# A change to a kernel

A Trainium2 kernel in Tile. Each change is traced through the code before it is run; then its result is given, and at the end why.

## The inputs

The reference program's inputs, by name, type and shape:

~~~text
L0_attn_hidden_states: float32 [1, 2048, 512]
L0_attn_q_w: float32 [512, 512]
L0_attn_q_b: float32 [512]
L0_attn_k_w: float32 [512, 512]
L0_attn_k_b: float32 [512]
L0_attn_v_w: float32 [512, 512]
L0_attn_v_b: float32 [512]
L0_attn_o_w: float32 [512, 512]
L0_attn_o_b: float32 [512]
L0_ffn_sw1: float32 [256, 512]
L0_ffn_swg: float32 [256, 512]
L0_ffn_sw2: float32 [512, 256]
L0_ffn_rw1: float32 [16, 256, 128]
L0_ffn_rwg: float32 [16, 256, 128]
L0_ffn_rw2: float32 [16, 128, 256]
L0_ffn_Wg: float32 [16, 512]
L0_ffn_Wdown: float32 [128, 512]
L0_ffn_Wup: float32 [512, 128]
L0_ffn_biases: float32 [16]
L1_attn_w_qkv: float32 [512, 1536]
L1_attn_w_out: float32 [512, 512]
L1_attn_q_gamma: float32 [32]
L1_attn_k_gamma: float32 [32]
L1_ffn_w_router: float32 [512]
L1_ffn_wq: float32 [512, 2048]
L1_ffn_bq: float32 [2048]
L1_ffn_wk: float32 [512, 1024]
L1_ffn_bk: float32 [1024]
L1_ffn_wv: float32 [512, 1024]
L1_ffn_bv: float32 [1024]
L1_ffn_wo: float32 [2048, 512]
L1_ffn_w_gate: float32 [512, 2048]
L1_ffn_w_up: float32 [512, 2048]
L1_ffn_w_down: float32 [2048, 512]
L1_ffn_ln1_w: float32 [512]
L1_ffn_ln2_w: float32 [512]
~~~

## The kernel

This version passes the check below. Parts that the changes do not touch are left out, as marked.

~~~python
import math
from contextlib import ExitStack
from itertools import chain
import numpy as np
import concourse.bass as bass
import concourse.tile as tile
from concourse import mybir
from concourse._compat import with_exitstack
from concourse.masks import make_block_diagonal, make_identity
F32 = mybir.dt.float32
BF16 = mybir.dt.bfloat16
AF = mybir.ActivationFunctionType
ALU = mybir.AluOpType
AX = mybir.AxisListType
PSUM = bass.MemoryType.PSUM
P = 128
T = 2048
NT = T // P
D = 512
NC = D // P
HEADS, HD = 16, 32
TB = 512
NTB = T // TB
E, TOPK, LAT, HID = 16, 8, 128, 256
WIN = 1024
NWB = WIN // P + 1
K2 = T // 8
NH2, NKV2, HD2 = 16, 8, 128
INTER = 2048
NEG = -1e30
LOW = -3e38
@with_exitstack
def two_layer_kernel(ctx: ExitStack, tc: tile.TileContext, a: dict, out: bass.AP):
    nc = tc.nc
    V, S, G, PE = nc.vector, nc.scalar, nc.gpsimd, nc.tensor
    cpool = ctx.enter_context(tc.tile_pool(name="consts", bufs=1))
    keep = ctx.enter_context(tc.tile_pool(name="keep", bufs=1))
    def const(shape, name, pool=cpool, dtype=F32):
        return pool.tile(shape, dtype, tag=name, name=name)
# ... lines 40 to 55 left out
    def load(eng, dst, src):
        eng.dma_start(out=dst, in_=src)
    def layernorm_stats(pool, dst, src, name):
        st = pool.tile([P, 6], F32, tag="bnst", name=name)
        V.bn_stats(out=st, in_=src)
        V.bn_aggr(out=dst, in_=st)
    def rsqrt_into(dst, var, eps, scale=1.0):
        S.activation(dst, var, AF.Sqrt, bias=eps, scale=scale)
        V.reciprocal(dst, dst)
    def normed(first, xr, pool):
        n = len(xr)
        mean = mv2[:, first : first + n, 0]
        rs = pool.tile([P, 4], F32, tag="rs2", name=f"rs2_{first}")
        sb = pool.tile([P, 2, 4], F32, tag="sb2", name=f"sb2_{first}")
# ... lines 70 to 72 left out
        for i, xt in enumerate(xr):
            t = first + i
            rows = slice(t * P, (t + 1) * P)
            xn = pool.tile([P, D], F32, tag="xn2", name=f"xn2_{t}")
            V.tensor_scalar(xn, xt, mv2[:, t, 0:1], rs[:, i : i + 1], ALU.subtract, ALU.mult)
            load(nc.sync, xn_d[rows, :], xn)
            sj = pool.tile([P, D], F32, tag="sj", name=f"sj_{t}", bufs=1)
# ... lines 80 to 86 left out
    def transpose4(pool, src_of, dst, name, copy, tag="tr"):
        tp = pool.tile([P, NC, P], F32, tag=tag, name=name)
        for c in range(NC):
            PE.transpose(tp[:, c, :], src_of(c), ident)
        copy(dst, tp)
    def vcopy(o, i):
        V.tensor_copy(o, i)
    def scopy(o, i):
        S.copy(o, i)
    wq_in = ExitStack()
    wq_pool = wq_in.enter_context(tc.tile_pool(name="wqp", bufs=1, side="right"))
# ... lines 98 to 100 left out
    with ExitStack() as l0:
        xp = xp_in.enter_context(tc.tile_pool(name="xp", bufs=1, side="right"))
        w0 = l0.enter_context(tc.tile_pool(name="w0", bufs=1))
        def weight(name, shape, src, pool=w0):
            t = const(shape, name, pool)
            load(nc.sync, t, src)
            return t
# ... lines 108 to 113 left out
        with ExitStack() as p1:
            w1 = p1.enter_context(tc.tile_pool(name="w1", bufs=1))
            wk1 = p1.enter_context(tc.tile_pool(name="wk1", bufs=2))
            ps_kv = p1.enter_context(tc.tile_pool(name="ps_kv", bufs=1, space=PSUM))
            ps1 = p1.enter_context(tc.tile_pool(name="ps1", bufs=2, space=PSUM))
            kc = "(c p) o -> p c o"
            x = {}
            def load_x(t):
                x[t] = wk1.tile([P, D], F32, tag="x", name=f"x_{t}", bufs=8)
                load(nc.sync, x[t], a["x"][t * P : (t + 1) * P, :])
# ... lines 124 to 154 left out
            def stats(lo, hi):
                for t in range(lo, hi):
                    layernorm_stats(wk1, mv[:, t, :], x[t], f"st_{t}")
                rsqrt_into(rstd[:, lo:hi], mv[:, lo:hi, 1], eps5)
            stats(0, 1)
            stats(1, 4)
            def gates(b):
                parts = ps1.tile([P, TB], F32, tag="mm", name=f"pgp_{b}")
# ... lines 163 to 167 left out
                gp = wk1.tile([P, TB], F32, tag="gp", name=f"gp_{b}", bufs=1)
                scopy(gp, parts)
                pg = ps1.tile([P, 4, E], F32, tag="tr", name=f"pg_{b}")
# ... lines 171 to 175 left out
            def ranked(b):
# ... lines 177 to 179 left out
                sc = wk1.tile([P, 4, E], F32, tag="sc", name=f"sc_{b}", bufs=1)
                V.tensor_tensor(sc, pr, rb.unsqueeze(1).to_broadcast([P, 4, E]), ALU.add)
                for i in range(4):
                    other = sc[:, i, :].unsqueeze(1).to_broadcast([P, E, E])
                    own = sc[:, i, :].unsqueeze(2).to_broadcast([P, E, E])
                    gt = wk1.tile([P, E, E], F32, tag="gt", name=f"gt_{b}_{i}")
                    eq = wk1.tile([P, E, E], F32, tag="eq", name=f"eq_{b}_{i}")
# ... lines 187 to 191 left out
            gx = [ps_kv.tile([P, D], F32, tag=f"gx{g}", name=f"gx{g}") for g in range(NC)]
            def gathered(t, kk, xn):
                for g in range(NC):
                    PE.matmul(
                        gx[g], kk[:, g * P : (g + 1) * P], xn, start=t == 0, stop=t == NT - 1
                    )
            before = None
            for t in range(NT):
# ... lines 200 to 225 left out
                xn = wk1.tile([P, D], F32, tag="xn", name=f"xn_{t}", bufs=3)
# ... lines 227 to 234 left out
                pk = ps1.tile([P, D], F32, tag="mm", name=f"pk_{t}")
                for c in range(NC):
                    PE.matmul(pk, xt[:, c, :], k_wT[:, c, :], start=c == 0, stop=c == NC - 1)
                kk = wk1.tile([P, D], F32, tag="kk", name=f"kk_{t}")
                V.tensor_tensor(kk, pk, kb, ALU.add)
                ke = wk1.tile([P, D], F32, tag="ke", name=f"ke_{t}")
# ... lines 241 to 244 left out
                if before is not None:
                    gathered(*before)
                before = t, kk, xn
                if t % 4 == 3 and t < NT - 1:
                    gates(t // 4)
                    ranked(t // 4)
            gathered(*before)
            gs = []
            for g in range(NC):
                gs.append(wk1.tile([P, D], F32, tag="gs", name=f"gs_{g}", bufs=4))
                (vcopy if g % 2 else scopy)(gs[g], gx[g])
            gates(NTB - 1)
            def turned_g(g):
                gT = wk1.tile([P, NC, P], F32, tag="ke", name=f"gT_{g}")
                transpose4(
                    ps1, lambda c: gs[g][:, c * P : (c + 1) * P], gT, f"trg_{g}",
                    scopy,
                )
                return gT
            gT = turned_g(0)
            for g in range(NC):
                cols = slice(g * P, (g + 1) * P)
                this, gT = gT, turned_g(g + 1) if g < NC - 1 else None
                kv = ps1.tile([P, P + 1], F32, tag="mm", name=f"kv_{g}")
# ... lines 269 to 273 left out
                ks = wk1.tile([P, 1], F32, tag="ks", name=f"ks_{g}")
# ... lines 275 to 279 left out
        with ExitStack() as p3:
            wk = p3.enter_context(tc.tile_pool(name="wk3", bufs=2, reuse_waits="tile"))
            ps_acc = p3.enter_context(
                tc.tile_pool(name="ps_acc", bufs=1, space=PSUM, reuse_waits="tile")
            )
            ps = p3.enter_context(tc.tile_pool(name="ps3", bufs=7, space=PSUM, reuse_waits="tile"))
            def mm(name):
                return ps.tile([P, TB], F32, tag="mm", name=name)
            def glu(pa, pg, dst, name):
                r = wk.tile([P, TB], F32, tag="r", name=f"r_{name}")
                S.activation(r, pg, AF.Relu)
                S.activation(r, r, AF.Square)
                V.tensor_tensor(dst, pa, r, ALU.mult)
            class Head:
                def __init__(self, b):
                    self.b = b
                    self.atT = wk.tile([P, NC, TB], F32, tag="atT", name=f"atT_{b}")
                    self.sh = wk.tile([P, 2, TB], F32, tag="sh", name=f"sh_{b}")
                def projected(self, g):
# ... lines 299 to 305 left out
                    qe = wk.tile([P, TB], F32, tag="qe", name=f"qe_{b}_{g}")
                    V.tensor_scalar(qe, pq, q_b[:, g : g + 1], 0.0, ALU.add, ALU.min)
                    qr = wk.tile([P, TB], F32, tag="qr", name=f"qr_{b}_{g}")
                    S.activation(qr, pq, AF.Relu, bias=q_b[:, g : g + 1])
# ... lines 310 to 312 left out
                def divided(self, g, qe, qr):
                    b = self.b
                    pz = mm(f"pz_{b}_{g}")
                    PE.matmul(pz, bdz[:, g, :], qe, start=True, stop=True)
                    V.tensor_scalar_add(qr, pz, 1e-6)
                    V.reciprocal(qr, qr)
                    V.tensor_tensor(self.atT[:, g, :], qe, qr, ALU.mult)
                def latent(self):
                    b = self.b
                    pl = mm(f"pl_{b}")
                    for c in range(NC):
                        PE.matmul(
                            pl, WdT[:, c, :], xnT[b][:, c, :], start=c == 0, stop=c == NC - 1
                        )
                    self.xl = wk.tile([P, TB], F32, tag="xl", name=f"xl_{b}")
                    scopy(self.xl, pl)
                def shared(self, j):
                    b = self.b
                    hb = slice(j * P, (j + 1) * P)
                    pa, pg = mm(f"sa_{b}_{j}"), mm(f"sg_{b}_{j}")
                    for wT, pp in ((swgT, pg), (sw1T, pa)):
                        for c in range(NC):
                            PE.matmul(
                                pp, wT[:, c, hb], xnT[b][:, c, :],
                                start=c == 0, stop=c == NC - 1,
                            )
                    glu(pa, pg, self.sh[:, j, :], f"s{b}_{j}")
                def steps(self):
                    last = self.projected(0)
                    yield
                    self.latent()
                    yield
                    for g in range(1, NC):
                        this = self.projected(g)
                        yield
                        self.divided(*last)
                        last = this
                        if g < NC - 1:
                            self.shared(g - 1)
                        yield
                    self.divided(*last)
                    yield
            def expert_weights():
# ... lines 356 to 361 left out
                for q in range(NTB):
# ... lines 363 to 367 left out
                    ws = wk.tile([E, TB], F32, tag="xw", name=f"ws_{q}", bufs=3)
                    scopy(ws, wp)
                    load(nc.sync, w_d[:, q * TB : (q + 1) * TB], ws)
            def folded():
                for g in range(NC):
                    pb = mm(f"pb_{g}")
                    PE.transpose(pb[:, 0:P], bd[:, g, :], ident)
                    scopy(bd[:, g, :], pb[:, 0:P])
                for g in range(NC):
                    pw = mm(f"pw_{g}")
                    PE.matmul(pw, bd[:, g, :], o_wT[:, g, :], start=True, stop=True)
                    scopy(o_wT[:, g, :], pw)
# ... lines 380 to 388 left out
            for b in range(NTB):
# ... lines 390 to 393 left out
                acc = ps_acc.tile([P, TB], F32, tag="acc", name=f"acc_{b}")
                late = []
                def gathered(behind):
                    while len(late) > behind:
                        e, j, h = late.pop(0)
                        PE.matmul(
                            acc, rw2T[:, j, e, :], h,
                            start=e == 0 and j == 0, stop=e == E - 1 and j == 1,
                        )
                for e in range(E):
                    xw = wk.tile([P, TB], F32, tag="xw", name=f"xw_{b}_{e}", bufs=3)
# ... lines 405 to 408 left out
                    for j in range(2):
# ... lines 410 to 414 left out
                        h = wk.tile([P, TB], F32, tag="h", name=f"h_{b}_{e}_{j}", bufs=4)
                        glu(pa, pg, h, f"e{b}_{e}_{j}")
                        late.append((e, j, h))
                        gathered(2)
                    if e >= 4 or b == 0:
                        next(steps, None)
                gathered(0)
                accT = wk.tile([P, TB], F32, tag="accT", name=f"accT_{b}", bufs=1)
                scopy(accT, acc)
                if b == NTB - 1:
                    xp_in.close()
                    def pool(name, bufs):
                        return p4.enter_context(
                            tc.tile_pool(name=name, bufs=bufs, side="right", reuse_waits="tile")
                        )
                    w4, xq, xt4 = pool("w4", 1), pool("xq", 3), pool("xt4", 3)
                    xnq = {}
                    def load_xn(t):
                        xnq[t] = xq.tile([P, D], F32, tag="xn", name=f"xnq_{t}")
                        load(nc.sync, xnq[t], xn_d[t * P : (t + 1) * P, :])
                    def turned(t, pool, tag):
                        xn = xnq.pop(t)
                        if t + 2 < NT:
                            load_xn(t + 2)
                        xnt = xt4.tile([P, NC, P], F32, tag="xnt", name=f"xnt_{t}")
                        transpose4(
                            pool, lambda c: xn[:, c * P : (c + 1) * P], xnt, f"tr2_{t}", scopy, tag
                        )
                        return xnt
# ... lines 444 to 451 left out
                for i in range(TB // P):
                    t = b * (TB // P) + i
                    xr.append(wk.tile([P, D], F32, tag="xr", name=f"xr_{t}", bufs=4))
                    load(nc.sync, xr[i], res_d[t * P : (t + 1) * P, :])
                for i in range(TB // P):
                    t = b * (TB // P) + i
                    tok = slice(i * P, (i + 1) * P)
                    if t == NT - 1:
                        xnt = turned(0, ps, "mm")
                    po = mm(f"po_{b}_{i}")
                    for g in range(NC):
                        PE.matmul(po, atT[:, g, tok], o_wT[:, g, :], start=g == 0, stop=False)
                    for j in range(2):
                        PE.matmul(po, sh[:, j, tok], sw2T[:, j, :], start=False, stop=False)
                    PE.matmul(po, accT[:, tok], WuT, start=False, stop=True)
                    V.tensor_tensor(xr[i], po, xr[i], ALU.add)
                    layernorm_stats(wk, mv2[:, t, :], xr[i], f"st2_{t}")
                    if b == NTB - 1:
# ... lines 470 to 472 left out
    l1 = ctx.enter_context(tc.tile_pool(name="l1", bufs=1, reuse_waits="tile"))
# ... lines 474 to 502 left out
    qkv = ctx.enter_context(tc.tile_pool(name="qkv", bufs=1, reuse_waits="tile"))
# ... lines 504 to 513 left out
    def maxima(i, ps_a):
        nb = min(i + 1, NWB)
        kb0 = i + 1 - nb
        nch = -(-nb // 4)
        mx, nm, pn = mxs[i % 2], nms[i % 2], parts[i % 2]
        for g in range(NC):
            lo = 0
            for c in range(nch):
                w = nb // nch + (c < nb % nch)
                ks = slice((kb0 + lo) * P, (kb0 + lo + w) * P)
                edge = nb == NWB and c == 0
                last = c == nch - 1
                pS = ps_a.tile([P, 4, 4 * P], F32, tag="a", name=f"pa_{i}_{g}_{c}")
                for h in range(4):
                    r = slice(h * HD, (h + 1) * HD)
                    PE.matmul(
                        pS[:, h, : w * P], qT[r, g, i * P : (i + 1) * P], kT[r, g, ks],
                        start=True, stop=not (edge or last),
                    )
                for h in range(4):
                    if edge:
                        PE.matmul(pS[:, h, 0:P], ident_b, mask_b[:, 0, :], start=False, stop=True)
                    if last:
                        PE.matmul(
                            pS[:, h, (w - 1) * P : w * P], ident_b, mask_b[:, 2, :],
# ... lines 539 to 548 left out
        def turn(pool, tag):
            tn = pool.tile([P, NC, P], BF16, tag=tag, name=f"tn_{i}")
            for g in range(NC):
                PE.transpose(tn[:, g, :], pn[:, g].rearrange("p h d -> p (h d)"), ident_b)
            scopy(negT[:, :, i * P : (i + 1) * P], tn)
        yield turn
    class Steps:
        def __init__(self, ps_a):
            self.ps_a, self.pool, self.tag, self.rate = ps_a, None, None, 0.0
            self.steps, self.now, self.owed, self.done, self.turn = iter(()), -1, 0.0, 0, None
        def place(self, pool, tag, rate):
            self.pool, self.tag, self.rate = pool, tag, rate
        def some(self, below=NT, weight=1.0):
            self.owed += self.rate * weight
            while self.owed >= 1.0 - 1e-6:
                if not self.one(below):
                    self.owed = 0.0
                else:
                    self.owed -= 1.0
# ... lines 568 to 583 left out
        def turned(self):
            if self.turn is not None:
                self.turn(self.pool, self.tag)
                self.turn = None
        def rest(self):
            while self.one():
                pass
    def rows_of(j):
        return bass.IndirectOffsetOnAxis(ap=idx[:, j : j + 1], axis=0)
    def gather(dst, src, j):
        G.indirect_dma_start(out=dst, out_offset=None, in_=src[:, :], in_offset=rows_of(j))
    tight = dict(space=PSUM, reuse_waits="tile")
    NSTEPS = sum(NC * -(-min(i + 1, NWB) // 4) for i in range(NT))
    pa_in = ExitStack()
    ps_a = pa_in.enter_context(tc.tile_pool(name="ps_a", bufs=1, **tight))
    early = Steps(ps_a)
    with p4:
        wka, r5, wk = pool("wka", 2), pool("r5", 1), pool("wk4", 2)
        ps = p4.enter_context(tc.tile_pool(name="ps4", bufs=3, **tight))
        ps_t = p4.enter_context(tc.tile_pool(name="ps_t4", bufs=1, **tight))
# ... lines 604 to 606 left out
        HH = HD // 2
# ... lines 608 to 620 left out
        def normed_qk(t, pp):
            qk = wk.tile([P, 2, HEADS, HD], F32, tag="qk", name=f"qk_{t}")
            t1 = wka.tile([P, 2, HEADS, HD], F32, tag="t1", name=f"t1_{t}")
            rr = wka.tile([P, 2, HEADS], F32, tag="rr", name=f"rr_{t}")
# ... lines 625 to 637 left out
            t2 = wka.tile([P, 2, HEADS, HD], F32, tag="t2", name=f"t2_{t}")
# ... lines 639 to 646 left out
        def turned_qk(t, qk, j):
            dst, cp = ((qT, scopy), (kT, vcopy))[j]
            transpose4(
                ps_t, lambda g: qk[:, j, 4 * g : 4 * g + 4, :].rearrange("p h d -> p (h d)"),
                dst[:, :, t * P : (t + 1) * P], f"trqk_{t}_{j}", cp,
            )
        def routing():
# ... lines 654 to 670 left out
            def small(name, n=NT, dtype=F32):
                return const([P, n], name, r5, dtype)
            STEPS = (512, 4, 1)
# ... lines 674 to 692 left out
            def read(src, name):
                dst = wk.tile(src.shape, F32, tag="read", name=name)
                scopy(dst, src)
                return dst
            def largest(m, first, name):
                load(nc.sync, row_d, m)
                row = r5.tile([P, NT * P], F32, tag="row", name=f"row_{name}")
# ... lines 700 to 704 left out
                for k, step in enumerate(STEPS):
                    thr = wk.tile([P, 1], F32, tag="thr", name=f"thr_{name}{k}")
                    V.tensor_tensor(thr, steps[:, k : k + 1], base, ALU.add)
                    ge = r5.tile([P, NT * P], BF16, tag="ge", name=f"ge_{name}{k}")
                    cnt = wk.tile([P, 1], F32, tag="cnt", name=f"cnt_{name}{k}")
# ... lines 710 to 713 left out
                    pc = ps_t.tile([P, 1], F32, tag="tr", name=f"pc_{name}{k}")
# ... lines 715 to 717 left out
                return base
            th = yield from largest(hi, -32768, "h")
            low, above = small("low"), small("above")
            G.tensor_scalar(low, hi, th, None, ALU.is_equal)
            G.tensor_tensor(low, low, lo, ALU.mult)
            G.tensor_scalar(above, hi, th, 1e6, ALU.is_gt, ALU.mult)
            G.tensor_tensor(low, above, low, ALU.add)
            tl = yield from largest(low, 1, "l")
            same, inc, turn = small("same"), small("inc"), small("turn")
            G.tensor_scalar(above, low, tl, None, ALU.is_gt)
            G.tensor_scalar(same, low, tl, None, ALU.is_equal)
            def in_front(which, more, name):
# ... lines 730 to 739 left out
                pl = ps_t.tile([P, NT], F32, tag="tr", name=name)
# ... lines 741 to 750 left out
            while n >= 1:
                G.tensor_tensor(total[:, 0:n], total[:, 0:n], total[:, n : 2 * n], ALU.add)
                n //= 2
            pe = yield from in_front(same, total[:, 0:1], "ties")
            sel = small("sel")
            G.tensor_scalar(sel, pe, K2 - 0.5, None, ALU.is_lt)
            G.tensor_tensor(sel, sel, same, ALU.mult)
            G.tensor_tensor(sel, sel, above, ALU.add)
            pl = yield from in_front(sel, None, "place")
            pos = const([P, NT, 3], "pos", r5)
            G.tensor_scalar_add(pos[:, :, 1], tokc[:, :, 0], float(K2))
# ... lines 762 to 765 left out
            for n in range(4):
                place = wka.tile([P, 2 * HEADS], mybir.dt.int32, tag="rr", name=f"place_{n}")
# ... lines 768 to 774 left out
                for _ in range(4):
                    yield
            while len(gathering) < 1:
                yield
            lists = xt4.tile([P, 4, 2, 2], F32, tag="xnt", name="lists")
# ... lines 780 to 783 left out
            G.tensor_tensor(listed, lists[:, 0], lists[:, 2], ALU.add)
            while len(gathering) < 2:
                yield
            tok = xt4.tile([P, 2], F32, tag="xnt", name="tok")
            G.tensor_copy(tok, listed[:, :, 0])
            G.tensor_copy(idx, tok)
            for j in range(2):
                gather(xs[:, j, :], xn_d, j)
                gather(rope2[:, j, :], a["rope2"], j)
            while len(gathering) < 3:
                yield
            nil = xt4.tile([P, 1], F32, tag="xnt", name="nil")
# ... lines 796 to 801 left out
        for t in range(NT):
            pp = []
            for j in range(3):
                pj = ps.tile([P, D], F32, tag="pj", name=f"p{j}_{t}")
# ... lines 806 to 824 left out
            vt = wk.tile([P, D], F32, tag="vt", name=f"vt_{t}")
# ... lines 826 to 832 left out
        for _ in route:
            pass
    wq_in.close()
    with ExitStack() as p5:
        f5 = p5.enter_context(tc.tile_pool(name="f5", bufs=1, side="right", reuse_waits="tile"))
        fw = p5.enter_context(tc.tile_pool(name="fw", bufs=5, side="right", reuse_waits="tile"))
        wk = p5.enter_context(tc.tile_pool(name="wk6", bufs=2, side="right", reuse_waits="tile"))
        ps = p5.enter_context(tc.tile_pool(name="ps6", bufs=4, **tight))
        late = early
        late.place(ps, "mm", (NSTEPS - late.done) / 182.0)
        def stream(src, name):
            t = fw.tile([P, NC, D], F32, tag="fw", name=name)
            load(nc.sync, t, src.rearrange("(c p) o -> p c o", p=P))
            return t
# ... lines 847 to 852 left out
        def rms_norm_T(src, which, name):
            hT = wk.tile([P, NC, K2], F32, tag="hT", name=f"hT_{name}", bufs=1)
            for j in range(2):
                ss = wk.tile([P, 1], F32, tag="ss", name=f"ss_{name}_{j}")
                h = wk.tile([P, D], F32, tag="qv", name=f"hn_{name}_{j}", bufs=1)
# ... lines 858 to 860 left out
                tp = ps.tile([P, NC, P], F32, tag="mm", name=f"trh_{name}_{j}")
# ... lines 862 to 868 left out
        def project(hT, wt, j, bias, dst, name):
            pj = ps.tile([P, D], F32, tag="mm", name=name)
            for c in range(NC):
                PE.matmul(
                    pj, hT[:, c, j * P : (j + 1) * P], wt[:, c, :], start=c == 0, stop=c == NC - 1
                )
                if c % 2:
                    late.some(weight=1.7)
            V.tensor_tensor(dst, pj, bias, ALU.add)
        hT = rms_norm_T(xs, 0, "a")
        NHC = D // HD2
        HH2 = HD2 // 2
        def rope_project(w_in, b_in, ch, dst, name):
            cs = slice(ch * D, (ch + 1) * D)
            wt = stream(w_in[:, cs], f"{name}w_{ch}")
            bt = wk.tile([P, D], F32, tag="bt", name=f"{name}b_{ch}")
            load(nc.sync, bt, b_in[cs].partition_broadcast(P))
            for j in range(2):
                qv = wk.tile([P, NHC, HD2], F32, tag="qv", name=f"{name}v_{ch}_{j}", bufs=1)
                project(hT, wt, j, bt, qv.rearrange("p h d -> p (h d)"), f"{name}p_{ch}_{j}")
                cos = rope2[:, j, 0:HH2].unsqueeze(1)
                sin = rope2[:, j, HH2:P].unsqueeze(1)
                r1 = wk.tile([P, NHC, HD2], F32, tag="r1", name=f"{name}r1_{ch}_{j}", bufs=2)
                r2 = wk.tile([P, NHC, HD2], F32, tag="r2", name=f"{name}r2_{ch}_{j}", bufs=1)
                half = [P, NHC, HH2]
                lo, hi = slice(0, HH2), slice(HH2, HD2)
                for s in (lo, hi):
                    G.tensor_tensor(r1[:, :, s], qv[:, :, s], cos.to_broadcast(half), ALU.mult)
                G.tensor_tensor(r2[:, :, lo], qv[:, :, hi], sin.to_broadcast(half), ALU.mult)
                G.tensor_tensor(r2[:, :, hi], qv[:, :, lo], sin.to_broadcast(half), ALU.mult)
                G.tensor_tensor(r1[:, :, lo], r1[:, :, lo], r2[:, :, lo], ALU.subtract)
                G.tensor_tensor(r1[:, :, hi], r1[:, :, hi], r2[:, :, hi], ALU.add)
                yield lambda j=j, r1=r1: transpose4(
                    ps, lambda c: r1[:, c, :], dst[:, :, j * P : (j + 1) * P],
                    f"{name}t_{ch}_{j}", scopy, tag="mm",
                )
        turning = []
        def turn():
            if turning:
                turning.pop(0)()
        def rope_projected(*args):
            for later in rope_project(*args):
                turn()
                turning.append(later)
        for ch in range(NKV2 // NHC):
            rope_projected(a["wk"], a["bk"], ch, k2T[:, ch * NHC : (ch + 1) * NHC, :], "k2")
        def values():
            for ch in range(NKV2 * HD2 // D):
                cs = slice(ch * D, (ch + 1) * D)
                wt = stream(a["wv"][:, cs], f"v2w_{ch}")
                bt = wk.tile([P, D], F32, tag="bt", name=f"v2b_{ch}")
                load(nc.sync, bt, a["bv"][cs].partition_broadcast(P))
                for j in range(2):
                    project(hT, wt, j, bt, v2[:, j, cs], f"v2p_{ch}_{j}")
                    turn()
        oT = f5.tile([P, NH2, K2], F32, tag="big", name="oT")
        def queries(ch):
            q2T = wk.tile([P, NHC, K2], F32, tag="q2T", name=f"q2T_{ch}")
            rope_projected(a["wq"], a["bq"], ch, q2T, "q2")
            return q2T
        def attend(ch, q2T):
            rep = NH2 // NKV2
            probs = []
            for j in range(2):
                n = (j + 1) * P
                nm = f"{ch}_{j}"
                pr = wk.tile([P, NHC, K2], F32, tag="pr", name=f"pr_{nm}")
                mx = wk.tile([P, 2, NHC], F32, tag="mx2", name=f"mx2_{nm}")
                for h0 in range(0, NHC, 2):
                    pS = ps.tile([P, 2, K2], F32, tag="mm", name=f"s2_{nm}_{h0}")
                    for hh in range(2):
                        h = h0 + hh
                        PE.matmul(
                            pS[:, hh, :n], q2T[:, h, j * P : (j + 1) * P],
                            k2T[:, (ch * NHC + h) // rep, 0:n], start=True, stop=True,
                        )
                    V.scalar_tensor_tensor(
                        pr[:, h0 : h0 + 2, :n], pS[:, :, :n], 1.0 / math.sqrt(HD2),
                        mask[:, 2 - j : 3, :].rearrange("p b k -> p (b k)").unsqueeze(1)
                        .to_broadcast([P, 2, n]), ALU.mult, ALU.add,
                    )
                late.some(weight=0.9 * (j + 1))
                V.tensor_reduce(mx[:, 0, :], pr[:, :, :n], AX.X, ALU.max, negate=True)
                for hl in range(NHC):
                    S.activation(
                        pr[:, hl, :n], pr[:, hl, :n], AF.Exp, bias=mx[:, 0, hl : hl + 1],
                        accum_out=mx[:, 1, hl : hl + 1],
                    )
                V.reciprocal(mx[:, 1, :], mx[:, 1, :])
                for hl in range(NHC):
                    S.activation(
                        pr[:, hl, :n], pr[:, hl, :n], AF.Copy, scale=mx[:, 1, hl : hl + 1]
                    )
                probs.append(pr)
            yield
            for j in range(2):
                nm = f"{ch}_{j}"
                pT = []
                for b in range(j + 1):
                    pT.append(wk.tile([P, NHC, P], F32, tag="pT", name=f"pT_{nm}_{b}"))
                    transpose4(
                        ps, lambda c: probs[j][:, c, b * P : (b + 1) * P], pT[b],
                        f"trp_{nm}_{b}", scopy, tag="mm",
                    )
                late.some(weight=0.5 * (j + 1))
                po = ps.tile([P, NHC, P], F32, tag="mm", name=f"o2_{nm}")
                for h0 in range(0, NHC, rep):
                    kvh = (ch * NHC + h0) // rep
                    for b in range(j + 1):
                        PE.matmul(
                            po[:, h0 : h0 + rep, :].rearrange("p h q -> p (h q)"),
                            v2[:, b, kvh * HD2 : (kvh + 1) * HD2],
                            pT[b][:, h0 : h0 + rep, :].rearrange("p h q -> p (h q)"),
                            start=b == 0, stop=b == j,
                        )
                late.some(weight=0.9 * (j + 1))
                vcopy(oT[:, ch * NHC : (ch + 1) * NHC, j * P : (j + 1) * P], po)
            yield
        def attended(ch):
            wt = stream(a["wo"][ch * D : (ch + 1) * D, :], f"wo_{ch}")
            for i in range(NC):
                h = ch * NC + i
                for j in range(2):
                    PE.matmul(
                        pa[j], oT[:, h, j * P : (j + 1) * P], wt[:, i, :],
                        start=h == 0, stop=h == NH2 - 1,
                    )
                late.some(weight=1.7)
        waiting = None
        for ch in range(NH2 // NHC):
            q2T = queries(ch)
            if waiting is not None:
                next(waiting)
            else:
                values()
            turn()
            waiting = attend(ch, q2T)
            next(waiting)
        pa = [ps.tile([P, D], F32, tag="mm", name=f"pao_{j}") for j in range(2)]
        for ch in range(NH2 // NHC - 1):
            attended(ch)
        next(waiting)
        attended(NH2 // NHC - 1)
        for j in range(2):
            scopy(delta[:, j, :], pa[j])
            V.tensor_tensor(xs[:, j, :], xs[:, j, :], delta[:, j, :], ALU.add)
        hT = rms_norm_T(xs, 1, "b")
        NFC = INTER // D
        act = f5.tile([P, INTER // P, K2], F32, tag="big", name="act")
        for ch in range(NFC):
            cs = slice(ch * D, (ch + 1) * D)
            wg = stream(a["w_gate"][:, cs], f"wg_{ch}")
            wu = stream(a["w_up"][:, cs], f"wu_{ch}")
            for i in range(NC):
                fs = slice(i * P, (i + 1) * P)
                pg = ps.tile([P, K2], F32, tag="mm", name=f"mg_{ch}_{i}")
                for c in range(NC):
                    PE.matmul(pg, wg[:, c, fs], hT[:, c, :], start=c == 0, stop=c == NC - 1)
                late.some(weight=1.7)
                pu = ps.tile([P, K2], F32, tag="mm", name=f"mu_{ch}_{i}")
                for c in range(NC):
                    PE.matmul(pu, wu[:, c, fs], hT[:, c, :], start=c == 0, stop=c == NC - 1)
                late.some(weight=1.7)
                sg = wk.tile([P, K2], F32, tag="sg", name=f"sg_{ch}_{i}")
                S.activation(sg, pg, AF.Silu)
                V.tensor_tensor(act[:, ch * NC + i, :], pu, sg, ALU.mult)
        pm = [ps.tile([P, D], F32, tag="mm", name=f"pm_{j}") for j in range(2)]
        for ch in range(NFC):
            wd = stream(a["w_down"][ch * D : (ch + 1) * D, :], f"wd_{ch}")
            for i in range(NC):
                f = ch * NC + i
                for j in range(2):
                    PE.matmul(
                        pm[j], act[:, f, j * P : (j + 1) * P], wd[:, i, :],
                        start=f == 0, stop=f == INTER // P - 1,
                    )
                late.some(weight=1.7)
        late.rest()
        gate = wk.tile([P, 2], F32, tag="sg", name="gate")
        S.activation(gate, listed[:, :, 1], AF.Exp, scale=-1.0)
        V.tensor_scalar_add(gate, gate, 1.0)
        V.reciprocal(gate, gate)
        for j in range(2):
            V.tensor_tensor(delta[:, j, :], pm[j], delta[:, j, :], ALU.add)
            V.tensor_scalar_mul(delta[:, j, :], delta[:, j, :], gate[:, j : j + 1])
            G.indirect_dma_start(
                out=res_d[:, :], out_offset=rows_of(j), in_=delta[:, j, :], in_offset=None,
                compute_op=ALU.add,
            )
    pa_in.close()
    vo_pool = ctx.enter_context(
        tc.tile_pool(name="vo_pool", bufs=1, side="right", reuse_waits="tile")
    )
    vs = {}
    for q in (2, 1, 0, 3):
        vs[q] = const([P, 4, D], f"v{q}", vo_pool)
        load(
            nc.sync, vs[q], v_d[4 * q * P : (4 * q + 4) * P, :].rearrange("(t p) d -> p t d", p=P)
        )
    w_out = const([P, NC, D], "w_out", vo_pool)
    load(nc.sync, w_out, a["w_out"].rearrange("(c p) o -> p c o", p=P))
    pt = ctx.enter_context(tc.tile_pool(name="pt", bufs=8, reuse_waits="tile"))
    acc_pool = ctx.enter_context(tc.tile_pool(name="acc_pool", bufs=2, reuse_waits="tile"))
    wk = ctx.enter_context(tc.tile_pool(name="wk7", bufs=2, reuse_waits="tile"))
    ps_s = ctx.enter_context(tc.tile_pool(name="ps_s", bufs=3, **tight))
    ps_v = ctx.enter_context(tc.tile_pool(name="ps_v7", bufs=1, **tight))
    QT = 4
    def units(Q):
        one = [
            (kb, max(QT * Q, kb), min(QT * Q + QT - 1, kb + NWB - 1))
            for kb in range(max(0, QT * Q - NWB + 1), QT * Q + QT)
        ]
        whole = [[u] for u in one if u[2] - u[1] == QT - 1]
        part = [u for u in one if u[2] - u[1] < QT - 1]
        tails = [u for u in part if u[1] == QT * Q]
        heads = {u[1]: u for u in part if u[1] > QT * Q}
        both = [[u, heads.pop(u[2] + 1)] for u in tails]
        whole.sort(key=lambda u: (u[0][0] != QT * Q, u[0][0] + NWB - 1 == u[0][2]))
        return whole + both + [[u] for u in heads.values()]
    def probabilities(g, unit, name, base):
        q0, q1 = unit[0][1] * P, (unit[-1][2] + 1) * P
        n = q1 - q0
        pS = [
            ps_s.tile([P, 2, QT * P], F32, tag="s", name=f"ps_{name}_{hp}") for hp in range(2)
        ]
        for m, (kb, t0, t1) in enumerate(unit):
            for h in range(4):
                r = slice(h * HD, (h + 1) * HD)
                PE.matmul(
                    pS[h // 2][:, h % 2, t0 * P - q0 : (t1 + 1) * P - q0],
                    kT[r, g, kb * P : (kb + 1) * P], qT[r, g, t0 * P : (t1 + 1) * P],
                    start=m == 0, stop=False, skip_group_check=True,
                )
        edge = unit[0][2] == unit[0][0] + NWB - 1
        causal = unit[-1][1] == unit[-1][0]
        spots = []
        if edge and causal and len(unit) == 2:
            spots = [(unit[0][2], 0, 2)]
        else:
            spots += [(unit[0][2], 0, 1)] if edge else []
            spots += [(unit[-1][1], 1, 2)] if causal else []
        for h in range(4):
            r = slice(h * HD, h * HD + 2)
            PE.matmul(
                pS[h // 2][:, h % 2, :n], ones_b[r, :], negT[r, g, q0:q1], start=False,
                stop=not spots, skip_group_check=True,
            )
        for m, (tile_, m0, m1) in enumerate(spots):
            s = slice(tile_ * P - q0, tile_ * P - q0 + (m1 - m0) * P)
            for h in range(4):
                PE.matmul(
                    pS[h // 2][:, h % 2, s], ident_b,
                    maskT_b[:, m0:m1, :].rearrange("p m k -> p (m k)"), start=False,
                    stop=m == len(spots) - 1, skip_group_check=True,
                )
        got = []
        for hp in range(2):
            if base:
                pT = acc_pool.tile([P, 2, QT * P], F32, tag=f"acc{hp}", name=f"acc_{name}_{hp}")
            else:
                pT = pt.tile([P, 2, QT * P], F32, tag="pt", name=f"pt_{name}_{hp}")
            S.activation(pT[:, :, :n], pS[hp][:, :, :n], AF.Exp)
            got.append(pT)
        return got
    def output(i, aT, j0):
        rows = slice(i * P, (i + 1) * P)
        res = wk.tile([P, D], F32, tag="res", name=f"res_{i}")
        load(nc.sync, res, res_d[rows, :])
        po = ps_s.tile([P, D], F32, tag="s", name=f"po_{i}")
        for g in range(NC):
            PE.matmul(
                po, aT[:, g, j0 : j0 + P], w_out[:, g, :], start=g == 0, stop=g == NC - 1
            )
        o = wk.tile([P, D], F32, tag="o", name=f"o_{i}")
        V.tensor_tensor(o, po, res, ALU.add)
        load(nc.sync, out[rows, :], o)
    class Group:
        def __init__(self, Q, g, aT):
            self.Q, self.g, self.aT, self.us = Q, g, aT, units(Q)
            self.av = self.sm = None
            self.acc = []
        def summed(self, n):
            if (self.Q, self.g) == (NT // QT - 1, NC - 1) and n == len(self.us) - 2:
                return True
            return self.Q > 1 and n == len(self.us) - 1
        def values(self, n, got):
            Q, g, unit = self.Q, self.g, self.us[n]
            if n == 0:
                self.av = ps_v.tile([P, QT * P], F32, tag="av", name=f"av_{Q}_{g}")
            q0, o = unit[0][1] * P, QT * Q * P
            for kb, t0, t1 in unit:
                for h in range(4):
                    hs = slice((4 * g + h) * HD, (4 * g + h + 1) * HD)
                    PE.matmul(
                        self.av[h * HD : (h + 1) * HD, t0 * P - o : (t1 + 1) * P - o],
                        vs[kb // 4][:, kb % 4, hs], got[h // 2][:, h % 2, t0 * P - q0 : (t1 + 1) * P - q0],
                        start=n == 0, stop=n == len(self.us) - 1 and kb == unit[-1][0],
                        skip_group_check=True,
                    )
            if n == len(self.us) - 1:
                scopy(self.aT[:, g, :], self.av)
        def sums(self, got, q0, q1, last):
            first = self.sm is None
            if first:
                self.sm = ps_v.tile([P, QT * P], F32, tag="sm", name=f"sm_{self.Q}_{self.g}")
            for h in range(4):
                PE.matmul(
                    self.sm[h * HD : (h + 1) * HD, q0:q1], ones_f,
                    got[h // 2][:, h % 2, : q1 - q0], start=first, stop=last,
                    skip_group_check=True,
                )
        def gathered(self, n, got):
            unit, o = self.us[n], QT * self.Q * P
            q0, q1 = unit[0][1] * P - o, (unit[-1][2] + 1) * P - o
            if n == 0:
                self.acc = got
            elif self.summed(n):
                self.sums(got, q0, q1, False)
            else:
                eng = G if n % 2 else V
                for hp in range(2):
                    part = self.acc[hp][:, :, q0:q1]
                    eng.tensor_tensor(part, part, got[hp][:, :, : q1 - q0], ALU.add)
        def ending(self):
            Q, g, aT = self.Q, self.g, self.aT
            for _ in range(3):
                yield
            self.sums(self.acc, 0, QT * P, True)
            for j in range(QT):
                js = slice(j * P, (j + 1) * P)
                V.reciprocal(self.sm[:, js], self.sm[:, js])
                V.tensor_tensor(aT[:, g, js], aT[:, g, js], self.sm[:, js], ALU.mult)
                if j % 2:
                    yield
            if g == NC - 1:
                for j in range(QT):
                    output(QT * Q + j, aT, j * P)
                    yield
    pending, ending = None, iter(())
    order = [(Q, g) for g in range(NC) for Q in (2, 0)]
    order += [(Q, g) for Q in (1, 3) for g in range(NC)]
    outputs = {}
    for Q, g in order:
        if g == 0:
            outputs[Q] = wk.tile([P, NC, QT * P], F32, tag="aT", name=f"aT_{Q}")
        group = Group(Q, g, outputs[Q])
        for n, unit in enumerate(group.us):
            name = f"{Q}_{g}_{n}"
            got = probabilities(g, unit, name, n == 0)
            if (Q, g, n) == (2, 0, 1):
                early.place(ps_s, "s", 0.0)
                early.turned()
            if pending is not None:
                pending[0].values(*pending[1:])
                pending[0].gathered(*pending[1:])
                if pending[1] == len(pending[0].us) - 1:
                    for _ in ending:
                        pass
                    ending = pending[0].ending()
            next(ending, None)
            pending = (group, n, got)
    group.values(*pending[1:])
    group.gathered(*pending[1:])
    for _ in ending:
        pass
    for _ in group.ending():
        pass
def _rope(n, dim):
    inv = (np.float32(1.0) / np.float32(10000.0) ** (np.arange(0, dim, 2, dtype=np.float32) / np.float32(dim))).astype(np.float32)
    ang = np.arange(n, dtype=np.float32)[:, None] * inv[None, :]
    return np.cos(ang).astype(np.float32), np.sin(ang).astype(np.float32)
def _layouts(inputs):
    g = {k: np.asarray(w) for k, w in inputs.items()}
    a0, f0, a1, f1 = "L0_attn_", "L0_ffn_", "L1_attn_", "L1_ffn_"
    d = {"x": g[a0 + "hidden_states"].reshape(T, D)}
    for n in "qkvo":
        d[n + "_wT"] = g[f"{a0}{n}_w"].T
        d[n + "_b"] = g[f"{a0}{n}_b"]
    d["q_b"] = d["q_b"].reshape(NC, P).T
    d["sw1T"], d["swgT"], d["sw2T"] = (g[f0 + n].T for n in ("sw1", "swg", "sw2"))
    d["rw1T"], d["rwgT"], d["rw2T"] = (g[f0 + n].transpose(2, 0, 1) for n in ("rw1", "rwg", "rw2"))
    d["WgT"], d["WdT"], d["WuT"] = (g[f0 + n].T for n in ("Wg", "Wdown", "Wup"))
    d["rbias"] = g[f0 + "biases"]
    for n in ("w_qkv", "w_out", "q_gamma", "k_gamma"):
        d[n] = g[a1 + n]
    for n in ("w_router", "wq", "bq", "wk", "bk", "wv", "bv", "wo", "w_gate", "w_up", "w_down"):
        d[n] = g[f1 + n]
    for n in ("ln1_w", "ln2_w"):
        d[n] = g[f1 + n].reshape(NC, P).T
    cos, sin = _rope(T, HD)
    d["cos1"] = np.concatenate([cos, cos], 1)
    d["sin1"] = np.concatenate([-sin, sin], 1)
    d["rope2"] = np.concatenate(_rope(T, HD2), 1)
    for n in ("cos1", "sin1"):
        d[n] = d[n].reshape(NT, P, HD).transpose(1, 0, 2)
    return {k: np.ascontiguousarray(w) for k, w in d.items()}
def kernel(**inputs):
    import concourse.bacc as bacc
    from concourse.bass_utils import run_bass_kernel_spmd
    nc = bacc.Bacc("TRN2", target_bir_lowering=False, num_devices=1)
    arrays, aps = {}, {}
    for name, w in _layouts(inputs).items():
        arrays[f"in_{name}"] = w
        aps[name] = nc.dram_tensor(
            f"in_{name}", w.shape, mybir.dt.from_np(w.dtype), kind="ExternalInput"
        ).ap()
    out = nc.dram_tensor("out_0", (T, D), F32, kind="ExternalOutput").ap()
    with tile.TileContext(nc) as tc:
        two_layer_kernel(tc, aps, out)
    r = run_bass_kernel_spmd(nc, [arrays], core_ids=[0])
    return r.results[0]["out_0"].reshape(1, T, D)
~~~

## The check

Each version is built for the chip and then run in the instruction-level simulator with its race detector on. The run must end, and the outputs must be finite and agree with the reference within bounds. A version can fail by a data race, a semaphore race, a deadlock, NaN or inf, wrong values, a read of memory that it has not written, or a refusal by the build. The simulator fills memory that was never written with NaN and refuses most reads of bytes that still belong to an earlier tile. Tile gives a tile its slot at its first write; tiles of one tag take their slots in the order in which the code first writes them, while other ready work may be reordered; a deadlock over slots is found when the kernel is built. The race detector takes semaphore waits and drains, with what follows from them, as order. Queue order serves between TensorE's matmuls and transposes, except in the row-tile case below; on another engine it does not order a compute instruction's write after an earlier compute instruction's read, whatever the distance. It also counts as data races, when nothing orders them, two engines on one PSUM bank and 32-partition quadrant, reads included; two matmuls from different row tiles of one tiling mode into one bank and quadrant; and two Pool instructions in which different Q7 cores both read or both write the same 16 partitions, the cores being counted from each operand's start partition. A wait on an engine's compute instruction covers its earlier compute instructions. Most reads of SBUF or PSUM bytes last written under another tensor's name are refused, padding included.

## Change 1, to the kernel above

~~~diff
--- before.py
+++ after.py
@@ -1067,7 +1067,7 @@
         )
     w_out = const([P, NC, D], "w_out", vo_pool)
     load(nc.sync, w_out, a["w_out"].rearrange("(c p) o -> p c o", p=P))
-    pt = ctx.enter_context(tc.tile_pool(name="pt", bufs=8, reuse_waits="tile"))
+    pt = ctx.enter_context(tc.tile_pool(name="pt", bufs=6, reuse_waits="tile"))
     acc_pool = ctx.enter_context(tc.tile_pool(name="acc_pool", bufs=2, reuse_waits="tile"))
     wk = ctx.enter_context(tc.tile_pool(name="wk7", bufs=2, reuse_waits="tile"))
     ps_s = ctx.enter_context(tc.tile_pool(name="ps_s", bufs=3, **tight))
@@ -1130,18 +1130,22 @@
             S.activation(pT[:, :, :n], pS[hp][:, :, :n], AF.Exp)
             got.append(pT)
         return got
-    def output(i, aT, j0):
+    def output(i, aT, j0, pool, tag):
         rows = slice(i * P, (i + 1) * P)
         res = wk.tile([P, D], F32, tag="res", name=f"res_{i}")
         load(nc.sync, res, res_d[rows, :])
-        po = ps_s.tile([P, D], F32, tag="s", name=f"po_{i}")
+        po = pool.tile([P, D], F32, tag=tag, name=f"po_{i}")
         for g in range(NC):
             PE.matmul(
                 po, aT[:, g, j0 : j0 + P], w_out[:, g, :], start=g == 0, stop=g == NC - 1
             )
+            if g == 1:
+                yield
         o = wk.tile([P, D], F32, tag="o", name=f"o_{i}")
         V.tensor_tensor(o, po, res, ALU.add)
         load(nc.sync, out[rows, :], o)
+        yield
+    ready = []
     class Group:
         def __init__(self, Q, g, aT):
             self.Q, self.g, self.aT, self.us = Q, g, aT, units(Q)
@@ -1200,17 +1204,17 @@
                 V.tensor_tensor(aT[:, g, js], aT[:, g, js], self.sm[:, js], ALU.mult)
                 if j % 2:
                     yield
+            for _ in range(min(2, len(ready))):
+                yield from output(*ready.pop(0), ps_v, "sm")
             if g == NC - 1:
-                for j in range(QT):
-                    output(QT * Q + j, aT, j * P)
-                    yield
+                ready.extend((QT * Q + j, aT, j * P) for j in range(QT))
     pending, ending = None, iter(())
     order = [(Q, g) for g in range(NC) for Q in (2, 0)]
     order += [(Q, g) for Q in (1, 3) for g in range(NC)]
     outputs = {}
     for Q, g in order:
         if g == 0:
-            outputs[Q] = wk.tile([P, NC, QT * P], F32, tag="aT", name=f"aT_{Q}")
+            outputs[Q] = wk.tile([P, NC, QT * P], F32, tag="aT", name=f"aT_{Q}", bufs=3)
         group = Group(Q, g, outputs[Q])
         for n, unit in enumerate(group.us):
             name = f"{Q}_{g}_{n}"
@@ -1220,10 +1224,12 @@
                 early.turned()
             if pending is not None:
                 pending[0].values(*pending[1:])
-                pending[0].gathered(*pending[1:])
-                if pending[1] == len(pending[0].us) - 1:
+                last = pending[1] == len(pending[0].us) - 1
+                if last:
                     for _ in ending:
                         pass
+                pending[0].gathered(*pending[1:])
+                if last:
                     ending = pending[0].ending()
             next(ending, None)
             pending = (group, n, got)
@@ -1233,6 +1239,9 @@
         pass
     for _ in group.ending():
         pass
+    for args in ready:
+        for _ in output(*args, ps_s, "s"):
+            pass
 def _rope(n, dim):
     inv = (np.float32(1.0) / np.float32(10000.0) ** (np.arange(0, dim, 2, dtype=np.float32) / np.float32(dim))).astype(np.float32)
     ang = np.arange(n, dtype=np.float32)[:, None] * inv[None, :]
~~~

### Trace

1. The diff, hunk by hunk.
   - Pool `pt`: `bufs=8` becomes 6.
   - `output` takes `pool, tag`; `po` comes from that pool. It becomes a generator that yields after `g == 1` and at its end.
   - A list `ready` is added.
   - `Group.ending` now runs up to two outputs from `ready` with `po` in `ps_v` tag `"sm"`, and for `g == NC - 1` queues its own four instead of running them.
   - `aT` in `wk7` gets `bufs=3`.
   - In the main loop, the old `ending` is drained before the last `gathered` of a group, where it was drained after.
   - After the loop, the remaining `ready` entries run with `ps_s` tag `"s"`.

2. Space. A `pt` tile is `[P, 2, QT * P]` F32, 4096 bytes per partition; two fewer frees 8192. An `aT` tile is `[P, NC, QT * P]` F32, 4·512·4 = 8192 bytes; one more costs 8192. The SBUF total is equal. In PSUM, `ps_s` has 3 slots of 4096 bytes (6 banks), and `ps_v` has `av` and `sm` at one bank each: 8. The new `po` is `[P, D]` F32, 2048 bytes, the size of `sm`, so the tag does not grow. This closes.

3. Do six `pt` slots suffice? A unit takes two tiles. `probabilities` for unit n+1 is written before `values` and `gathered` for unit n, so two units (four tiles) are held at once in code order. The seventh tile needs the release of a unit whose `gathered` is already written. Moving `gathered` behind the drain keeps it ahead of the next `probabilities`. No cycle arises from this.

4. Which outputs run when? The order is (2,0),(0,0),(2,1),(0,1),(2,2),(0,2),(2,3),(0,3),(1,0..3),(3,0..3). An ending runs while the following group is processed.
   - ending(2,3), during (0,3): `ready` empty; queues 8..11.
   - ending(0,3), during (1,0): runs 8, 9; queues 0..3.
   - ending(1,0): 10, 11. ending(1,1): 0, 1. ending(1,2): 2, 3.
   - ending(1,3), during (3,0): `ready` empty; queues 4..7.
   - ending(3,0): 4, 5. ending(3,1): 6, 7. ending(3,2): nothing.
   - ending(3,3): queues 12..15, which the final loop runs.
   
   All sixteen row blocks are written once, and names such as `po_8` occur once. `ready` is not changed during the final `for args in ready`.

5. Is an `aT` complete when read? Output 8 reads all four `g` of `aT_2`. The last is scaled in ending(2,3), which is exhausted before ending(0,3) begins. `aT_0` is scaled for g=3 early in ending(0,3) and read from ending(1,1). `aT_1` finishes in ending(1,3) and is read from ending(3,0). `aT_3` finishes in `group.ending()`, before the final loop.

6. `aT` slots. First writes are the `scopy(self.aT[:, g, :], self.av)` at each group's last unit: `aT_2`, `aT_0`, `aT_1` fill three slots. `aT_3` needs one at the end of (3,0). Output 11 is the last reader of `aT_2` and sits in ending(1,0), drained at the latest at the end of (1,1). So the release precedes the request. With two slots, `aT_1` would have met live tiles; the third covers it.

7. The single `sm` slot: can a group's sum tile and a `po` want it crosswise? For Q of 2 or 3 the first `sm` write is in `gathered` of the last unit. The new order is `for _ in ending: pass`, then `gathered`, so every `po` of the old ending is fully written and read first in code order. The new ending then adds the closing `self.sums(self.acc, 0, QT * P, True)`, does the reciprocals and products, and only then starts a `po`. For Q of 0 or 1 the first `sm` write is inside the ending itself. In code order the uses of the slot come strictly one after another.

8. The exception is `summed` for (3,3), true already at n = len−2. Q=3 has kb 4..15: six whole units (7..12) and three pairs, nine units. n=7 is gathered in the n=8 iteration, where no drain precedes it. ending(3,2) is advanced at n=0,1,2 (three plain yields), n=3 (sums and two columns), n=4 (other two), and ends at n=5 because `ready` is empty by step 4. So `sm_3_2` is finished before `sm_3_3` is first written. The code after the loop still calls `gathered` before draining, and by then there is nothing left to drain.

9. Could the yield inside `po` deadlock? Between its second and third matmul, PE receives the next `probabilities` and `values`. These need `ps_s` slots freed by ScalarE Exp, and Exp needs `pt` slots freed by earlier `gathered`. None waits for `po`. `V.tensor_tensor(o, po, res, ALU.add)` comes after the second half in code, so VectorE is not parked in front of work PE needs. `res` is loaded before the yield, with two slots; the output before it has finished by then. No cycle.

10. Is `acc` reuse disturbed? `acc` of group k is read by the sums at the fourth step of ending(k); the shortest next group, Q=0, has four units (one whole, three heads), so that step is reached at n=3, before group k+2 writes the slot at its n=0. The extra yields all come after that step, so the count is unchanged.

11. Accumulation bits. `po` opens with `start=True` over 128 partitions of its bank; the Trainium skill's PSUM page states that the clear covers the bank across the written quadrants. The next `sums` opens with `start=first` on each 32-partition quadrant. The matmuls interleaved at the yield go to `ps_s` or `av` banks, so the open `po` group keeps its bits. `sums` was closed with `stop=True` before `po` starts.

12. Bank conflicts and operands. `sm` was read and written by VectorE; `po` follows in the same slot, and its first matmul waits for those accesses through the slot release. The next `sm` waits for the VectorE add likewise. Across matmuls into this bank, both kinds contract over 128 rows, so no different row tiles meet. The add has one PSUM input, `po`, and `res` in SBUF, which is legal.

13. The final outputs use `ps_s`, tag `"s"`, as the earlier version did. `res_d` reads stay behind the scatter adds in the code, through the same DRAM tensor. The names `last`, `ready` and `args` shadow nothing in the printed closures. The body of `one` is left out, but the change alters none of its calls.

14. Weighing: no fault was found. The riskiest new access is `po` in the single `sm` slot, closed by draining `ending` ahead of `gathered`, and for (3,3) by `ready` being empty during ending(3,2). The forecast is that the version passes.

Verdict before the run: it passes the check (chance of passing: 92 in 100).

### Result

The version passed the check. It also gave the right result on a Trainium2 chip.

## Why change 1 passed

A near version deadlocked:

~~~text
DeadlockException: Deadlock detected!
Tile aT_1_8296 (needed by I-8527, InstTensorCopy from kernel.py::95) is waiting for a slot of tag 'aT' of pool 'wk7' (bufs=2); all of that tag's slots are held by aT_0_7140, aT_2_6920.
Tile res_0_8860 (needed by I-8861, InstDMACopy from kernel.py::57) is waiting for a slot of tag 'res' of pool 'wk7' (bufs=2); all of that tag's slots are held by res_10_8651, res_11_8709.
Tile av_1_1_8549 (needed by I-8550, InstMatmult from kernel.py::1166) is waiting for a slot of tag 'av' of pool 'ps_v7' (bufs=1); all of that tag's slots are held by av_1_0_8340.
[cut]
~~~

From that version to this one:

~~~diff
--- before.py
+++ after.py
@@ -1068,5 +1068,5 @@
     w_out = const([P, NC, D], "w_out", vo_pool)
     load(nc.sync, w_out, a["w_out"].rearrange("(c p) o -> p c o", p=P))
-    pt = ctx.enter_context(tc.tile_pool(name="pt", bufs=8, reuse_waits="tile"))
+    pt = ctx.enter_context(tc.tile_pool(name="pt", bufs=6, reuse_waits="tile"))
     acc_pool = ctx.enter_context(tc.tile_pool(name="acc_pool", bufs=2, reuse_waits="tile"))
     wk = ctx.enter_context(tc.tile_pool(name="wk7", bufs=2, reuse_waits="tile"))
@@ -1215,5 +1215,5 @@
     for Q, g in order:
         if g == 0:
-            outputs[Q] = wk.tile([P, NC, QT * P], F32, tag="aT", name=f"aT_{Q}")
+            outputs[Q] = wk.tile([P, NC, QT * P], F32, tag="aT", name=f"aT_{Q}", bufs=3)
         group = Group(Q, g, outputs[Q])
         for n, unit in enumerate(group.us):
~~~

The easiest place to break is the slot for `aT_1`. Its first write is the `scopy` at the end of group (1,0). Outputs 10 and 11, the last readers of `aT_2`, come later, in ending(1,0), because `min(2, len(ready))` let only 8 and 9 out in ending(0,3). Outputs 0 to 3 still need `aT_0`.

With two slots this closes a ring. `aT_1` waits for `aT_2`; `aT_2` waits for `po_10` and `po_11`; these follow `sm_1_0` in the single `"sm"` slot; and `sm_1_0` is released only after the product that reads and writes `aT_1`. The near version's message shows it: `aT_1` waiting behind `aT_0` and `aT_2`, `res_10` and `res_11` held unconsumed, and `av_1_1` waiting on `av_1_0`, which that copy has yet to read. The `sm` link is likely, as the message is cut.

`bufs=3` on `aT` breaks the ring. `aT_3` then takes a freed slot, since output 11 is written before group (3,0) ends. The cut of `pt` from 8 to 6 frees the 8192 bytes the third `aT` costs; that it was needed for space is not run. The rule, that tiles of one tag take slots in the order in which the code first writes them, comes from the checker's terms; that `aT_0` and `aT_2` still held theirs comes from the message.

The trace in hindsight. Step 6 decided it: three live `aT` tiles, and output 11 written before `aT_3` needs a slot. Its remark that with two slots "`aT_1` would have met live tiles" is what the near run showed, though the step did not follow the ring through the `"sm"` slot. Step 8's nine units and the end of ending(3,2) at n=5 recount correctly, as do the schedule in step 4 and the bytes in step 2. The result settles the doubts on six `pt` slots (step 3), the single `sm` slot (steps 7 and 8) and the split `po` (steps 9 and 11). Step 13 touches the left-out body of `one`, which the change does not alter.

To carry over. When work that reads a tile is deferred past later groups, count how many tiles of that tag are live when the next one is first written. Then check whether the deferred readers queue, through another single-slot tag, behind something that needs that new tile.
